# A change to a kernel

A Trainium2 kernel in raw Bass. Each change is traced through the code before it is run; then its result is given, and at the end why.

## The inputs

From the reference program:

~~~python
kernel_name = 'mk_conv_preact_d2_conv_nchw256_r2_e0f8a0'
~~~

The reference program's inputs, by name, type and shape:

~~~text
x: float32 [4, 128, 32, 32]
L0_conv_w_off: float32 [27, 128, 3, 3]
L0_conv_b_off: float32 [27]
L0_conv_weight: float32 [128, 128, 3, 3]
L0_conv_bias: float32 [128]
L0_conv_gamma: float32 [128]
L0_conv_beta: float32 [128]
L1_conv_w1: float32 [128, 128, 3, 3]
L1_conv_gamma1: float32 [128]
L1_conv_beta1: float32 [128]
L1_conv_w2: float32 [128, 128, 3, 3]
L1_conv_gamma2: float32 [128]
L1_conv_beta2: float32 [128]
~~~

## The kernel

This version passes the check below. Parts that the changes do not touch are left out, as marked.

~~~python
from contextlib import ExitStack
import concourse.bass as bass
from concourse import mybir
F32 = mybir.dt.float32
F32R = mybir.dt.float32r
I32 = mybir.dt.int32
ALU = mybir.AluOpType
ACT = mybir.ActivationFunctionType
AX = mybir.AxisListType
B, C, H, W = 4, 128, 32, 32
P = 128
K = 3
TAPS = K * K
HW = H * W
OFFC = 3 * TAPS
GRP = 32
EPS = 1e-5
BIG = 512
# ... lines 19 to 22 left out
HALF = W // 2
COL0 = (0, W - WC)
PAIRS = (H + K - 1) // 2
CH = (PAIRS + 1) // 2
CHUNKS = B * CH
# ... lines 28 to 34 stand in the diff
SPECULATED = 3
RING = 2
ROWS = H + 2
PW = W + 2
TR = P // W
NT = HW // P
TILES = B * NT
def build(nc, x, w_off, b_off, wd, bias, gamma, beta, w1, g1, be1, w2, g2, be2, out):
# ... lines 43 to 47 left out
    with ExitStack() as ctx:
        def sb(name, shape, dt=F32, of=None):
            return (of or ctx).enter_context(nc.sbuf_tensor(name, shape, dt))
        def sem(name):
            return ctx.enter_context(nc.semaphore(name))
        GN0, GN8, GN1, BN1, BN2 = range(5)
        xs = sb("xs", [P, B, HW])
        xb = sb("xb", [P, B, HW])
        xhi = sb("xhi", [P, RING * ROWS, PW], F32R)
        xlo = sb("xlo", [P, RING * ROWS, PW], F32R)
        wraw = [sb(f"wraw{i}", [P, C * TAPS]) for i in range(2)]
        wdhi = sb("wdhi", [P, TAPS, P], F32R)
        wdlo = sb("wdlo", [P, TAPS, P], F32R)
        q1 = sb("q1", [P, TAPS, P], F32R)
# ... lines 62 to 68 stand in the diff
        xtt = sb("xtt", [P, 2, NT, 2, P], F32R)
        patch = sb("patch", [KW, PATCHES, 4, 2, P], F32R)
        zpad = sb("zpad", [K * W, 2 * P])
        ident = sb("ident", [P, P])
# ... lines 73 to 79 stand in the diff
        ci = sb("ci", [P, 4], I32)
        cf = sb("cf", [P, 4])
        coli = sb("coli", [P, K * WC], I32)
        rowi = sb("rowi", [P, WR], I32)
# ... lines 84 to 90 stand in the diff
        st = sb("st", [P, 5, 2 * B, 6])
        mv = sb("mv", [P, 5, B, 2])
# ... lines 93 to 95 left out
        with ExitStack() as own:
            shi = sb("shi", [KW, 2, TAPS * P], F32R, own)
            slo = sb("slo", [KW, 2, TAPS * P], F32R, own)
            vhi = sb("vhi", [P, VSLOTS, TAPS, W], F32R, own)
            vlo = sb("vlo", [P, VSLOTS, TAPS, W], F32R, own)
# ... lines 101 to 110 stand in the diff
            zany = sb("zany", [P, HW], F32, own)
            xwin = sb("xwin", [P, 2, 2, TR, W], F32R, own)
            xnt = sb("xnt", [P, HW], F32, own)
            cols = [sb(f"cols{m}", [P, NT * TR, W], F32, own) for m in range(2)]
            rows = [sb(f"rows{m}", [P, NT * TR, NT], F32, own) for m in range(2)]
            vany = sb("vany", [P, 2, 4, P], F32, own)
            sany = sb("sany", [P, 2, 4, P], F32, own)
            bxf = sb("bxf", [P, TAPS], F32, own)
            byf = sb("byf", [P, NT, TAPS * TR], F32, own)
            colf = sb("colf", [P, W], F32, own)
# ... lines 121 to 127 stand in the diff
        O_PS = PS[:, 7, 0:WROWS * W]
        Q_PS = PS[:, 2, P:P + K * P]
        FZ_PS = [PS[:, m, 0:P] for m in range(2)]
        FO_PS = [PS[:, 2 + m, 0:P] for m in range(2)]
        x_half = [sem(f"x_half{h}") for h in range(2)]
        x_in = [sem(f"x_in{b}") for b in range(B)]
        woff_in, wd_in, w1_in, w2_in, vec_in, boff_in = (
            sem(n) for n in ("woff_in", "wd_in", "w1_in", "w2_in", "vec_in", "boff_in"))
        gps, consts, dch, pads, zeroed, tabs, tab_ok = (
            sem(n) for n in ("gps", "consts", "dch", "pads", "zeroed", "tabs", "tab_ok"))
# ... lines 138 to 143 left out
        woff_t, woff_hi, woff_ok = sem("woff_t"), sem("woff_hi"), sem("woff_ok")
        wd_t, wd_hi, wd_ok = sem("wd_t"), sem("wd_hi"), sem("wd_ok")
        off_mm, off_tail, off_sum, off_t = (sem(n) for n in ("off_mm", "off_tail", "off_sum", "off_t"))
        rep_in = [sem(f"rep_in{b}") for b in range(B)]
        mask_ok, far_in, far_t, far_ok = (sem(n) for n in ("mask_ok", "far_in", "far_t", "far_ok"))
# ... lines 149 to 156 left out
        f_om, f_pos, f_xn, f_xl, f_xw, f_zmm, f_z, f_v, f_s, f_mm, f_y, f_any = (
            sem(n) for n in ("f_om", "f_pos", "f_xn", "f_xl", "f_xw", "f_zmm", "f_z", "f_v", "f_s", "f_mm", "f_y", "f_any"))
# ... lines 159 to 171 left out
        def group_sums(n, b):
            at = images(n, b)
# ... lines 174 to 207 left out
        def taps_at(n, u):
            s = 4 * (n % CH) + 2 * u
            return (K, TAPS) if s == 0 else (0, 2 * K) if s == H else (0, TAPS)
        def weights_at(m, n, part):
            v = m.rearrange("k (t p) -> k t p", p=P)
# ... lines 213 to 220 stand in the diff
        def hat_cols(n):
            return hat[:, n % HATS, TAPS * WR:HAT]
        def v_parts(n, u):
            s = 4 * (n % CH) + 2 * u
# ... lines 225 to 230 left out
            else:
                slot = s % 16
# ... lines 233 to 237 left out
        TAP_ORDER = [[K + 1] + [k for k in range(TAPS) if k != K + 1], [k for k in range(TAPS) if k != K + 1] + [K + 1]]
        def tap_rows(h, k):
            return (1 if (h, k // K) == (0, 0) else 0), H // 2 - (1 if (h, k // K) == (1, K - 1) else 0)
        def tap_out(m, h, k):
            r0, r1 = tap_rows(h, k)
            return square(m)[:, r0:r1, :]
        def tap_in(img, b, h, k):
            r0, r1 = tap_rows(h, k)
            r = b % RING * ROWS + h * (H // 2) + k // K
            return img[:, r + r0:r + r1, k % K:k % K + W]
        PARTS = ((0, 4), (4, TAPS))
        PIECES = ((8, 7), (6, 5, 4), (3, 2), (1, 0))
        def piece_at(n, place):
            m = 2 * n + place - 5
            b, r = m // (2 * CH), m % (2 * CH)
# ... lines 253 to 255 left out
            return p[0:2] if p and p[2] == len(PIECES) - 1 else None
        PIECES_SPECULATED = sum(piece_at(n, place) is not None for n in range(SPECULATED) for place in range(2))
# ... lines 258 to 263 stand in the diff
            for h in range(2):
                sp.dma_start(chunk(xs, h), chunk(x_v, h)).then_inc(x_half[h], 16)
            for b in range(1, B):
                sp.dma_start(xs[:, b, :], x_v[:, b, :]).then_inc(x_in[b], 16)
            sp.dma_start(wraw[0][:, :], w1.rearrange(flat)).then_inc(w1_in, 16)
# ... lines 269 to 275 stand in the diff
            def store_pixels(b):
# ... lines 277 to 289 stand in the diff
                    sp.wait_ge(xt_out[b], 16)
                if n >= PATCHES:
                    sp.wait_ge(v_mm, pairs_through(n - PATCHES))
                    sp.wait_ge(patch_in[n % PATCHES], patches_through(n - PATCHES))
                for m in range(2 * pairs(n)):
# ... lines 295 to 308 stand in the diff
            replicate(2)
            replicate(3)
            for n in range(PATCHES, CHUNKS):
                fetch_patches(n)
            for n in range(CHUNKS - PATCHES, CHUNKS):
                sp.wait_ge(patch_in[n % PATCHES], patches_through(n))
            for n in range(2 * B):
                if n not in ACT_STORES:
                    sp.wait_ge(out_ok[n], 1)
                    sp.dma_start(chunk(out_v, n), ychunk(n)).then_inc(out_done, 16)
            sp.wait_ge(out_done, 16 * 2 * B)
        @block.gpsimd
        def _(pool):
            g = nc.gpsimd
            g.memset(ident[:, :], 1.0).then_inc(gps, 1)
# ... lines 324 to 337 left out
            for img in (xhi, xlo):
                m = img[:, :, :].bitcast(F32)
                by_image = m.rearrange("p (b r) w -> p b r w", b=RING)
                for border in (by_image[:, :, 0, :], by_image[:, :, ROWS - 1, :], by_image[:, :, 1:ROWS - 1, 0:PW:PW - 1]):
                    g.memset(border, 0.0).then_inc(pads, 1)
# ... lines 343 to 349 stand in the diff
            g.iota(colw[:, :], [[1, W]], base=0, channel_multiplier=0).then_inc(consts, 1)
            g.iota(byi[:, :], [[TR, NT], [1, K], [0, K], [1, TR]], base=-1, channel_multiplier=0).then_inc(consts, 1)
            for i, arrived in enumerate((w1_in, w2_in)):
                pool.wait_ge(arrived, 16)
                n = C * TAPS
                for level in range(FOLDS):
                    src = wraw[i] if level == 0 else fold[i]
                    n //= 2
                    g.tensor_tensor(fold[i][:, 0:n], src[:, 0:n], src[:, n:2 * n], ALU.add).then_inc(tern_fold, 1)
                    pool.wait_ge(tern_fold, FOLDS * i + level + 1)
            def distances(n):
# ... lines 361 to 367 stand in the diff
                                om_at(n, 0).unsqueeze(3).to_broadcast([P, K, K, WR]),
                                rtab[:, :].unsqueeze(1).unsqueeze(1).to_broadcast([P, K, K, WR]), ALU.subtract).then_inc(hat_d, 1)
                g.tensor_tensor(hat_cols(n).rearrange("p (y x j) -> p y x j", y=K, x=K),
                                om_at(n, TAPS).unsqueeze(3).to_broadcast([P, K, K, WC]),
                                ctab[:, :, :].unsqueeze(1).to_broadcast([P, K, K, WC]), ALU.subtract).then_inc(hat_d, 1)
# ... lines 373 to 401 left out
        def _(pe):
# ... lines 403 to 406 left out
            for k in range(TAPS):
                last = t.transpose(PS[:, 0, k * OFFC:(k + 1) * OFFC], v[:, k, :], ident[0:OFFC, 0:OFFC])
            last.then_inc(woff_t, 1)
            def turn_deformable(m):
# ... lines 411 to 413 left out
                for k in range(K * m, K * m + K):
                    last = t.transpose(PS[:, 1 + m, (k % K) * P:(k % K + 1) * P], v[:, k, :], ident[:, :])
                last.then_inc(wd_t, 1)
            def group_mean(n, b):
# ... lines 418 to 420 left out
            def group_square(n, b):
# ... lines 422 to 428 left out
            def turn_image(b):
# ... lines 430 to 434 left out
                for k in range(NT):
                    last = t.transpose(T_PS[b % 2][:, k, :], plain(b)[:, k * P:(k + 1) * P], ident[:, :])
                last.then_inc(xt_mm, 1)
            def offset_part(b, h, part):
                if (b, h, part) == (0, 0, 0):
                    pe.wait_ge(xhi_top, 1)
                elif not part:
                    pe.wait_ge(xhi_ok, b + 1)
                else:
                    pe.wait_ge(xlo_ok, b + 1)
                if (b, h) == (1, 1):
# ... lines 446 to 460 stand in the diff
            pe.wait_ge(woff_ok, 1)
            pe.wait_ge(pads, 6)
            for part in range(2):
                for h in range(2):
# ... lines 465 to 476 stand in the diff
                    pe.wait_ge(slo_ok, 2 * n - 1 + part)
                else:
                    pe.wait_ge(xtlo_ok, B)
                m = P if pairs(n) == 2 else P // 2
                for tap in range(PARTS[part][0], min(PARTS[part][1], taps_at(n, pairs(n) - 1)[1])):
                    last = t.transpose(S_PS[:, tap * P:tap * P + m], vt[0:m, n % 2, tap, :], ident[0:m, 0:m])
                last.then_inc(s_mm, 1)
            def sample(n, u):
# ... lines 485 to 491 left out
                elif n == 0:
                    pe.wait_ge(off_sum, 2 * B)
                hi, lo = (m[:, n % 2, :].rearrange("k (t q w) -> k q t w", t=TAPS, q=4) for m in (shi, slo))
                t0, t1 = taps_at(n, u)
                for e in range(2):
                    m = 2 * u + e
                    at = (slice(None), slice(2 * u, 2 * u + 2), slice(t0, t1), slice(e * HALF, (e + 1) * HALF))
# ... lines 499 to 501 left out
                    last = t.matmul(v, patch[:, n % PATCHES, m, 1, :], hi[at], start=False, stop=True)
                last.then_inc(v_mm, 1)
            def combine(b, k, piece):
                if piece == 0:
                    pe.wait_ge(vlo_ok, pair_no(CH * b + 2 * k + 1, 1) + 1)
                    if (b, k) != (0, 0):
                        pe.wait_ge(y_ok, WGRPS * b + k)
                if piece == 1:
                    pe.wait_ge(vlo_ok, pair_no(CH * b + 2 * k + 2, 0) + 1)
                for tap in PIECES[piece]:
                    ky, kx = K - 1 - tap // K, tap % K
                    s = (WROWS * k + ky) % 16
                    hi, lo = (m[:, s:s + WROWS, tap, :] for m in (vhi, vlo))
                    w = K * ky + kx
                    t.matmul(O_PS, wdhi[:, w, :], hi, start=(tap == TAPS - 1), stop=False)
                    t.matmul(O_PS, wdhi[:, w, :], lo, start=False, stop=False)
                    last = t.matmul(O_PS, wdlo[:, w, :], hi, start=False, stop=(tap == 0))
# ... lines 519 to 525 stand in the diff
                    t.transpose(Q_PS[0:6, 0:P], tw[:, 0:6], ident[:, :]).then_inc(tern_tr, 1)
                else:
                    pe.wait_ge(tern_rd, 1)
                    t.matmul(Q_PS[:, P:P + 12], ones[0:6, :], tw[0:6, 8:20], start=True, stop=True).then_inc(tern_bc, 1)
            def turn_ternary(i):
# ... lines 531 to 534 left out
                for k in range(K):
                    last = t.transpose(Q_PS[:, k * P:(k + 1) * P], v[:, i % K * K + k, :], ident[:, :])
                last.then_inc(q_t, 1)
# ... lines 538 to 559 left out
            def slot(n):
                if n >= 0:
                    sample(n, 0)
                if piece_at(n, 0):
                    combine(*piece_at(n, 0))
                if n >= 0:
                    sample(n, 1)
                used = None
                if n >= 0 and n + 1 < CHUNKS:
                    pe.wait_ge(slo_ok, 2 * n + 4)
                    used = beside(n)
                if n + 2 < CHUNKS:
                    turn_weights_out(n + 2, 0)
                if piece_at(n, 1):
                    combine(*piece_at(n, 1))
                if n + 2 < CHUNKS:
                    if used:
                        pe.wait_ge(*used)
                    turn_weights_out(n + 2, 1)
            def conv_part(q, b, h, part, done):
                src, ready = ((xhi, xhi_ok), (xlo, xlo_ok))[part] if done is c1_mm else ((xhi, r1hi_ok), (xlo, r1lo_ok))[part]
                pe.wait_ge(ready, B + b + 1 if done is c1_mm else 2 * b + h + 1 + (h == 0))
                for i, k in enumerate(TAP_ORDER[part]):
                    last = t.matmul(tap_out(PS[:, 2 * b + h, :], h, k), q[:, k, :], tap_in(src, b, h, k),
                                    start=(i == 0 and part == 0), stop=(i == TAPS - 1 and part == 1))
                if part:
                    last.then_inc(done, 1)
            def convolutions():
# ... lines 588 to 597 left out
                        for sums, n, i in between.get((b, m - 1 if b == 0 else m), ()):
                            sums(n, i)
# ... lines 600 to 609 stand in the diff
            near = pe.value_load(fari[0:1, 0:1], min_val=0, max_val=1)
            with pe.If(near == 1):
                for n in range(SPECULATED, CHUNKS):
                    slot(n)
# ... lines 614 to 619 left out
            with pe.Else():
# ... lines 621 to 627 left out
                for b in range(B):
                    with pe.Fori(0, TAPS) as k:
# ... lines 630 to 638 left out
                        for pt in range(NT):
                            pe.wait_ge(f_z, (it + 1) * NT + 2)
                            pe.wait_ge(f_y, it * NT + pt + 1)
                            for j in range(NT):
                                if j % 4 == 0:
                                    pe.wait_ge(f_s, (it * NT + pt) * 2 + j // 4 + 1)
                                last = t.matmul(FO_PS[pt % 2], zany[:, j * P:(j + 1) * P], sany[:, j // 4, j % 4, :],
                                                start=(j == 0), stop=(j == NT - 1))
                            last.then_inc(f_mm, 1)
# ... lines 648 to 656 left out
                for part in range(2):
                    conv_part(q1, 0, 0, part, c1_mm)
                convolutions()
        @block.scalar
        def _(act):
            a = nc.scalar
# ... lines 663 to 674 stand in the diff
                    a.activation(nsm[:, n, 3, images(n, b)], nsm[:, n, 2, images(n, b)], ACT.Sqrt).then_inc(gn_std, 1)
                    return
# ... lines 677 to 682 left out
                a.activation(nsm[:, n, 3, images(n, b)], var, ACT.Sqrt, bias=eps[:, 0:1]).then_inc(gn_std, 1)
            def heads(n, b):
                act.wait_ge(gn_ok, order(n, b) + 1)
                if b >= RING:
                    act.wait_ge(off_mm if n == GN0 else c1_mm, 2 * (b - RING) + 2)
                parts = ((0, H // 2 + 1, xhi_top), (H // 2 + 1, H, xhi_ok)) if (n, b) == (GN0, 0) else ((0, H, xhi_ok),)
                for r0, r1, done in parts:
                    a.activation(inner(xhi, b)[:, r0:r1, :], square(xs[:, b, :])[:, r0:r1, :], ACT.Identity,
                                 bias=shift_of(n, b), scale=scale_of(n, b)).then_inc(done, 1)
            def whole(n, b):
                a.activation(plain(b), xs[:, b, :], ACT.Identity, bias=shift_of(n, b),
                             scale=scale_of(n, b)).then_inc(xn_ok, 1)
            def normalise_y(b):
                act.wait_ge(gn_ok, order(GN8, b) + 1)
                a.activation(plain(b), plain(b), ACT.Identity, bias=shift_of(GN8, b),
# ... lines 698 to 714 stand in the diff
                act.wait_ge(hat_d, 2 * n + 2)
                a.activation(v, v, ACT.Abs).then_inc(hat_a, 1)
                act.wait_ge(hat_a, n + 1)
                a.activation(v, v, ACT.Relu, scale=-1.0, bias=1.0).then_inc(hat_ok, 1)
            def weights_hi(n, part):
                act.wait_ge(s_mm, 2 * n + part + 1)
                if n >= 2:
                    act.wait_ge(v_mm, pairs_through(n - 2))
                a.activation(weights_at(shi[:, n % 2, :], n, part), weights_at(S_PS[:, 0:TAPS * P], n, part),
                             ACT.Copy).then_inc(shi_ok, 1)
            def sampled_hi(n, u):
# ... lines 726 to 728 left out
                for src, places in v_parts(n, u):
                    last = a.activation(places(vhi), src, ACT.Copy)
                last.then_inc(vhi_ok, 1)
# ... lines 732 to 759 left out
            def slot(n):
                if n >= 0:
                    sampled_hi(n, 0)
                if n + 4 < CHUNKS:
                    hats(n + 4)
                if ends_in(n):
                    output(*ends_in(n))
                if n in TURNS:
                    copy_weights(TURNS.index(n))
                if n >= 0:
                    sampled_hi(n, 1)
                if n + 2 < CHUNKS:
                    weights_hi(n + 2, 0)
                    weights_hi(n + 2, 1)
                beside(n)
            def finish():
# ... lines 776 to 785 left out
                for n, hi in [(1, 1), (0, 1), (1, 0)] + [(n, hi) for n in range(2, 2 * B) for hi in (1, 0)]:
# ... lines 787 to 790 left out
                    dst, src, done = ((chunk(r1, n), PS[:, n, :], r1_ok), (chunk_rows(xhi, n), square(PS[:, n, :]), r1hi_ok))[hi]
                    a.activation(dst, src, ACT.Relu, bias=shift_of(BN1, 0), scale=scale_of(BN1, 0)).then_inc(done, 1)
                root(BN2, 0)
                act.wait_ge(gn_ok, order(BN2, 0) + 1)
                for n in range(2 * B):
                    act.wait_ge(f_scaled, n + 1)
                    a.activation(ychunk(n), ychunk(n), ACT.Relu, bias=shift_of(BN2, 0)).then_inc(f_relu, 1)
# ... lines 798 to 804 left out
            for m in range(K):
                act.wait_ge(wd_t, m + 1)
                a.activation(wdhi[:, K * m:K * m + K, :], PS[:, 1 + m, 0:K * P].rearrange("p (k o) -> p k o", k=K),
                             ACT.Copy).then_inc(wd_hi, 1)
            heads(GN0, 1)
# ... lines 810 to 837 stand in the diff
                slot(n)
            act.wait_ge(far_ok, 1)
            near = act.value_load(fari[0:1, 0:1], min_val=0, max_val=1)
            with act.If(near == 1):
                for n in range(SPECULATED, CHUNKS):
                    slot(n)
# ... lines 844 to 847 left out
            with act.Else():
# ... lines 849 to 852 left out
                act.wait_ge(shi_ok, 2 * SPECULATED + 4)
# ... lines 854 to 861 stand in the diff
                    a.activation(inner(xhi, 0), square(xs[:, b, :]), ACT.Identity, bias=shift_of(GN0, b),
                                 scale=scale_of(GN0, b)).then_inc(f_xn, 1)
                    a.activation(xnt[:, :], xs[:, b, :], ACT.Identity, bias=shift_of(GN0, b),
                                 scale=scale_of(GN0, b)).then_inc(f_xn, 1)
                    with act.Fori(0, TAPS) as k:
                        it = b * TAPS + k
                        for j in range(NT):
                            act.wait_ge(f_zmm, it * NT + j + 1)
                            act.wait_ge(f_mm, it * NT)
                            a.activation(zany[:, j * P:(j + 1) * P], FZ_PS[j % 2], ACT.Copy).then_inc(f_z, 1)
# ... lines 872 to 886 left out
        def _(dve):
            d = nc.vector
            steps = [0]
            def link(ins):
                steps[0] += 1
                ins.then_inc(dch, 1)
# ... lines 893 to 899 stand in the diff
            def square_plus(out, a_, c_, scratch):
                if a_.shape[-1] == 1:
                    return d.scalar_tensor_tensor(out=out, in0=a_, scalar=a_, in1=c_, op0=ALU.mult, op1=ALU.add)
                link(d.tensor_tensor(scratch, a_, a_, ALU.mult))
                return d.tensor_tensor(out, scratch, c_, ALU.add)
# ... lines 905 to 910 left out
            def variance(n, b):
                s = small(n, b)
                if n in (BN1, BN2):
                    dve.wait_ge(gn_in, order(n, b) + 1)
                    d.tensor_scalar(s[4], mv[:, n, 0:1, 0], -1.0, None, ALU.mult)
                    d.tensor_scalar(s[7], mv[:, n, 0:1, 1], EPS, -0.5, ALU.add, ALU.mult).then_inc(gn_var, 1)
# ... lines 917 to 942 left out
            def half_stats(n, b, h):
                src = xs[:, b, :] if n != GN8 else plain(b)
                return d.bn_stats(st[:, n, 2 * b + h, :], src[:, h * BIG:(h + 1) * BIG])
            def image_stats(n, b, last=True, halves=(0, 1)):
                for h in halves:
                    if (n, b) == (GN0, 0):
                        dve.wait_ge(x_half[h], 16)
                    ins = half_stats(n, b, h)
                link(ins)
                ins = d.bn_aggr(mv[:, n, b, :], st[:, n, 2 * b:2 * b + 2, :])
# ... lines 953 to 957 left out
            def tails(n, b):
                dve.wait_ge(xn_ok, (B if n == GN1 else 0) + b + 1)
                d.tensor_tensor(inner(xlo, b), square(plain(b)), inner(xhi, b), ALU.subtract).then_inc(xlo_ok, 1)
# ... lines 961 to 998 left out
            def ternary(i):
                dve.wait_ge(tern_b, i + 1)
                d.scalar_tensor_tensor(out=wraw[i][:, :], in0=wraw[i][:, :], scalar=tw[:, 32 + i:33 + i], in1=wscr[:, :],
                                       op0=ALU.is_gt, op1=ALU.subtract).then_inc(tern_ok, 1)
            def tern_step(step):
                if step < 4:
                    weights_extreme(step)
                elif step == 4:
                    weights_sums()
                elif step == 5:
                    weights_reduce()
                elif step == 6:
                    weights_thresholds()
# ... lines 1012 to 1026 stand in the diff
                d.tensor_tensor(weights_at(slo[:, n % 2, :], n, part), weights_at(S_PS[:, 0:TAPS * P], n, part),
                                weights_at(shi[:, n % 2, :], n, part), ALU.subtract).then_inc(slo_ok, 1)
            def sampled_lo(n, u):
# ... lines 1030 to 1032 left out
                for src, places in v_parts(n, u):
                    last = d.tensor_tensor(places(vlo), src, places(vhi), ALU.subtract)
                last.then_inc(vlo_ok, 1)
# ... lines 1036 to 1066 left out
            def slot(n):
                if n >= 0:
                    sampled_lo(n, 0)
                    sums_read(n)
                    sampled_lo(n, 1)
                if n + 2 < CHUNKS:
                    weights_lo(n + 2, 0)
                    weights_lo(n + 2, 1)
                beside(n)
            def finish():
# ... lines 1077 to 1093 left out
                def conv_stats(n, done):
                    for m in range(2 * B):
                        dve.wait_ge(done, m + 1)
                        ins = d.bn_stats(st[:, n, m, :], PS[:, m, :])
# ... lines 1098 to 1103 left out
                d.tensor_scalar(chunk(r1, 0), PS[:, 0, :], scale_of(BN1, 0), shift_of(BN1, 0), ALU.mult, ALU.add).then_inc(r1_first, 1)
                dve.wait_ge(r1_first, 1)
                d.tensor_scalar(chunk(r1, 0), chunk(r1, 0), 0.0, None, ALU.max).then_inc(r1_first, 1)
                for n in range(2 * B):
                    dve.wait_ge(r1_ok, n) if n else dve.wait_ge(r1_first, 2)
                    dve.wait_ge(r1hi_ok, n + 1 + (n == 0))
                    d.tensor_tensor(chunk_rows(xlo, n), square(chunk(r1, n)), chunk_rows(xhi, n), ALU.subtract).then_inc(r1lo_ok, 1)
# ... lines 1111 to 1114 left out
                for n in range(2 * B):
                    d.scalar_tensor_tensor(out=ychunk(n), in0=PS[:, n, :], scalar=scale_of(BN2, 0), in1=chunk(r1, n),
                                           op0=ALU.mult, op1=ALU.add).then_inc(f_scaled, 1)
                for n in range(POOL_CHUNKS, 2 * B):
                    dve.wait_ge(f_relu, n + 1)
                    d.tensor_tensor(ychunk(n), ychunk(n), chunk(xs, n), ALU.add).then_inc(out_ok[n], 1)
            image_stats(GN0, 0)
# ... lines 1122 to 1129 stand in the diff
            tails(GN0, 0)
            scale_shift(GN0, 1)
            for m in range(K):
                dve.wait_ge(wd_hi, m + 1)
                d.tensor_tensor(wdlo[:, K * m:K * m + K, :], PS[:, 1 + m, 0:K * P].rearrange("p (k o) -> p k o", k=K),
                                wdhi[:, K * m:K * m + K, :], ALU.subtract).then_inc(wd_ok, 1)
# ... lines 1136 to 1145 left out
            link(d.scalar_tensor_tensor(out=cf[:, 0:1], in0=cf[:, 2:3], scalar=float(COL0[1]), in1=cf[:, 1:2],
                                        op0=ALU.mult, op1=ALU.subtract))
            d.tensor_scalar(ctab[:, :, :], ctab[:, :, :], cf[:, 0:1], None, ALU.add).then_inc(tab_ok, 1)
            d.tensor_scalar(rtab[:, :], rtab[:, :], cf[:, 3:4], None, ALU.subtract).then_inc(tab_ok, 1)
            deviation(GN0, 2)
            tails(GN0, 1)
            scale_shift(GN0, 2)
            def pixels_lo(b):
# ... lines 1154 to 1188 stand in the diff
                slot(n)
            dve.wait_ge(far_ok, 1)
            before = steps[0]
            near = dve.value_load(fari[0:1, 0:1], min_val=0, max_val=1)
            with dve.If(near == 1):
                for n in range(SPECULATED, CHUNKS):
                    slot(n)
                finish()
# ... lines 1197 to 1203 stand in the diff
                d.tensor_copy(byf[:, :, :].rearrange("p t n -> p (t n)"), byi[:, :])
                d.tensor_copy(bxf[:, :], bxi[:, :])
                d.tensor_copy(colf[:, :], colw[:, :]).then_inc(f_pos, 1)
                dve.wait_ge(f_pos, 2)
                d.tensor_scalar(bxf[:, :], bxf[:, :], cf[:, 1:2], None, ALU.add)
                d.tensor_scalar(rowj[:, :], colf[:, 0:NT], float(TR), cf[:, 2:3], ALU.mult, ALU.add).then_inc(f_pos, 1)
                dve.wait_ge(f_pos, 3)
                for b in range(B):
# ... lines 1212 to 1218 left out
                    d.tensor_copy(m_, o[:, :, 2 * TAPS:OFFC, :]).then_inc(f_pos, 1)
# ... lines 1220 to 1230 left out
                for b in range(B):
# ... lines 1232 to 1234 left out
                    with dve.Fori(0, TAPS) as k:
                        it = b * TAPS + k
                        done = [0]
                        def step(ins):
# ... lines 1239 to 1249 left out
                        at = (slice(None), slice(b * NT, (b + 1) * NT), bass.ds(k * TR, TR))
# ... lines 1251 to 1307 left out
~~~

## The check

Each version is built for the chip and then run in the instruction-level simulator with its race detector on. The run must end, and the outputs must be finite and agree with the reference within bounds. A version can fail by a data race, a semaphore race, a deadlock, NaN or inf, wrong values, a read of memory that it has not written, or a refusal by the build. The simulator fills memory that was never written with NaN and refuses most reads of bytes that still belong to an earlier tile. The race detector takes semaphore waits and drains, with what follows from them, as order. Queue order serves between TensorE's matmuls and transposes, except in the row-tile case below; on another engine it does not order a compute instruction's write after an earlier compute instruction's read, whatever the distance. It also counts as data races, when nothing orders them, two engines on one PSUM bank and 32-partition quadrant, reads included; two matmuls from different row tiles of one tiling mode into one bank and quadrant; and two Pool instructions in which different Q7 cores both read or both write the same 16 partitions, the cores being counted from each operand's start partition. A wait on an engine's compute instruction covers its earlier compute instructions. Most reads of SBUF or PSUM bytes last written under another tensor's name are refused, padding included.

## Change 1, to the kernel above

~~~diff
--- before.py
+++ after.py
@@ -28,7 +28,7 @@
 HAT = TAPS * (WR + WC)
 HATS = 4
 PATCHES = 4
-OMROWS = 4 * CH
+STACK = 3 * GRP
 VSLOTS = 18
 WROWS = 8
 WGRPS = H // WROWS
@@ -62,7 +62,7 @@
         with ExitStack() as own:
             wscr = sb("wscr", [P, C * TAPS], F32, own)
         q2 = sb("q2", [P, TAPS, P], F32R)
-        omr = sb("omr", [P, B, OMROWS, GRP])
+        omr = sb("omr", [P, B, K + 1, CH, GRP])
         hat = sb("hat", [P, HATS, HAT])
         rowm = sb("rowm", [P, 2, TAPS, WR])
         vt = sb("vt", [P, 2, TAPS, KW])
@@ -73,7 +73,7 @@
         g32 = sb("g32", [P, P])
         g16 = sb("g16", [P, P])
         ones = sb("ones", [P, P])
-        boffc = sb("boffc", [GRP, 1])
+        boffc = sb("boffc", [STACK, 1])
         warm = sb("warm", [GRP, 1])
         eps = sb("eps", [P, 1])
         vec = sb("vec", [P, 8])
@@ -84,7 +84,7 @@
         ctab = sb("ctab", [P, K, WC])
         rtab = sb("rtab", [P, WR])
         fari = sb("fari", [1, 1], I32)
-        far = sb("far", [GRP, B + 2])
+        far = sb("far", [P, B + 2])
         bxi = sb("bxi", [P, TAPS], I32)
         byi = sb("byi", [P, NT * TAPS * TR], I32)
         colw = sb("colw", [P, W], I32)
@@ -101,10 +101,9 @@
         with ExitStack() as own:
             sb("gap", [P, 2, 2, TAPS * P], F32, own)
             woff_raw = sb("woff_raw", [OFFC, C * TAPS], F32, own)
-            woffT = sb("woffT", [P, TAPS, P], F32R, own)
+            woffT = sb("woffT", [P, 2, K, STACK], F32R, own)
             wd_raw = sb("wd_raw", [P, C * TAPS], F32, own)
-            omt = sb("omt", [GRP, 2, BIG], F32, own)
-            omh = sb("omh", [GRP, 2, BIG], F32, own)
+            omc = sb("omc", [STACK, 2, ROWS * W], F32, own)
         with ExitStack() as own:
             omu = sb("omu", [P, B * H, GRP], F32, own)
             px, py, mask = (sb(n, [P, TILES, TAPS * TR], F32, own) for n in ("px", "py", "mask"))
@@ -121,7 +120,8 @@
             rowj = sb("rowj", [P, NT], F32, own)
         r1 = sb("r1", [P, B, HW])
         PS = ctx.enter_context(nc.psum_tensor("PS", [P, 2 * B, BIG], F32))
-        OFF_PS = [PS[:, 4 + m, :] for m in range(4)]
+        OFF_PS = [PS[0:STACK, 4 + m, :] for m in range(4)]
+        OM_PS = [PS[:, 4 + m, 0:4 * STACK].rearrange("p (j y c) -> p j y c", j=4, y=K) for m in range(4)]
         T_PS = [PS[:, 2 * m:2 * m + 2, :].rearrange("p a (k c) -> p (a k) c", c=P) for m in range(2)]
         S_PS = PS[0:KW, 0:3, :].rearrange("p a n -> p (a n)")
         V_PS = [PS[:, 3 + 2 * u:5 + 2 * u, 0:2 * TAPS * HALF] for u in range(2)]
@@ -213,8 +213,8 @@
             t0, t1 = PARTS[part]
             return v[:, t0:t1, :] if pairs(n) == 2 else v[:, t0:min(t1, 2 * K), 0:P // 2]
         def om_at(n, ch):
-            at = 4 * (n % CH) * GRP + ch + 2 * K
-            m = omr[:, n // CH, :, :].rearrange("p j c -> p (j c)")[:, at:at + K * (GRP - K)]
+            at = (n % CH) * GRP + ch + 2 * K
+            m = omr[:, n // CH, :, :, :].rearrange("p y j c -> p (y j c)")[:, at:at + K * (CH * GRP - K)]
             return m.rearrange("p (y c) -> p y c", y=K)[:, :, 0:K]
         def hat_rows(n):
             return hat[:, n % HATS, 0:TAPS * WR]
@@ -258,6 +258,9 @@
         assert PIECES_SPECULATED == 1
         TERN = SPECULATED
         TURNS = [TERN + m for m in (11, 12, 13, 14, 15, 20)]
+        woff_sum = PS[:, 0, 0:TAPS * OFFC].rearrange("p (y x o) -> p x y o", y=K, x=K)
+        def woff_part(lo):
+            return woffT[:, lo, :, :].rearrange("p x (y g) -> p x y g", y=K)[:, :, :, 0:OFFC]
         block = ctx.enter_context(nc.Block())
         @block.sync
         def _(sp):
@@ -269,7 +272,7 @@
             sp.dma_start(wraw[1][:, :], w2.rearrange(flat)).then_inc(w2_in, 16)
             for i, v in enumerate((bias, gamma, beta, g1, be1, g2, be2)):
                 sp.dma_start(vec[:, i:i + 1], v.rearrange("(c a) -> c a", a=1)).then_inc(vec_in, 16)
-            sp.wait_ge(pads, 9)
+            sp.wait_ge(pads, 10)
             for b in range(B + 1):
                 r = b * (H + K) * W
                 sp.dma_start(xt[r:r + K * W, :], zpad[:, :]).then_inc(zpad_out, 16)
@@ -277,13 +280,12 @@
                 sp.wait_ge(xtlo_ok, b + 1)
                 sp.dma_start(pixels(b), xtt[:, b % 2, :, :, :].rearrange("p k a c -> p k (a c)").bitcast(F32)).then_inc(xt_out[b], 16)
             def replicate(b):
-                sp.wait_ge(off_t, 2 * b + 2)
                 sp.wait_ge(mask_ok, b + 1)
-                for q in range(1, 4):
-                    j = max(0, 2 - q)
-                    n = H + 2 - q - j
-                    sp.dma_start(omr[q * GRP:(q + 1) * GRP, b, j:j + n, :],
-                                 omr[0:GRP, b, j + q:j + q + n, :]).then_inc(rep_in[b], 16)
+                for ky in range(1, K):
+                    for src, dst, j in ((0, ky * GRP, 0), (P - ky * GRP, 0, 1)):
+                        n = P - ky * GRP if j == 0 else ky * GRP
+                        sp.dma_start(omr[dst:dst + n, b, K - 1 - ky, j:j + H // 4, :],
+                                     omr[src:src + n, b, K - 1, 0:H // 4, :]).then_inc(rep_in[b], 16)
             def fetch_patches(n):
                 b = n // CH
                 if n % CH == 0:
@@ -295,14 +297,14 @@
                     r, c = b * (H + K) + 4 * (n % CH) + 2 * (m // 2), COL0[m % 2]
                     sp.dma_start(patch[:, n % PATCHES, m, :, :].rearrange("p a c -> p (a c)").bitcast(F32),
                                  xt_rows[r:r + WR, c:c + WC, :]).then_inc(patch_in[n % PATCHES], 16)
+            store_pixels(0)
             replicate(0)
-            store_pixels(0)
-            store_pixels(1)
             sp.wait_ge(zpad_out, 16 * (B + 1))
             fetch_patches(0)
+            store_pixels(1)
             fetch_patches(1)
+            replicate(1)
             store_pixels(2)
-            replicate(1)
             fetch_patches(2)
             fetch_patches(3)
             store_pixels(3)
@@ -343,7 +345,8 @@
             g.iota(ci[:, 0:1], [[0, 1]], base=0, channel_multiplier=1).then_inc(tabs, 1)
             g.iota(coli[:, :], [[-1, K], [1, WC]], base=1, channel_multiplier=0).then_inc(tabs, 1)
             g.iota(rowi[:, :], [[1, WR]], base=-2, channel_multiplier=0).then_inc(tabs, 1)
-            for border in (omr[:, :, 0:2, :], omr[:, :, H - 1:OMROWS, :], zpad[:, :]):
+            for border in (omr[:, :, :, 0:CH:CH - 1, :].rearrange("p b y j c -> p (b y) j c"), omc[:, :, 0:W],
+                           omc[:, :, (H + 1) * W:ROWS * W], zpad[:, :]):
                 g.memset(border, 0.0).then_inc(pads, 1)
             g.memset(ones[:, :], 1.0).then_inc(consts, 1)
             g.iota(bxi[:, :], [[0, K], [1, K]], base=-1, channel_multiplier=0).then_inc(consts, 1)
@@ -361,7 +364,7 @@
                 if n == 0:
                     pool.wait_ge(tab_ok, 2)
                 if n % CH == 0:
-                    pool.wait_ge(rep_in[n // CH], 48)
+                    pool.wait_ge(rep_in[n // CH], 64)
                 if n >= HATS:
                     pool.wait_ge(vt_ok, n - HATS + 1)
                 g.tensor_tensor(hat_rows(n).rearrange("p (y x r) -> p y x r", y=K, x=K),
@@ -446,15 +449,29 @@
                     pe.wait_ge(gn_var, order(GN0, 2) + 1)
                 if b >= 2:
                     pe.wait_ge(off_sum, 2 * b + h - 3)
-                for i, k in enumerate(TAP_ORDER[part]):
-                    last = t.matmul(tap_out(OFF_PS[(2 * b + h) % 4], h, k), woffT[:, k, :], tap_in((xhi, xlo)[part], b, h, k),
-                                    start=(i == 0 and part == 0), stop=(i == TAPS - 1 and part == 1))
+                r = b % RING * ROWS + 1 + h * (H // 2)
+                for kx, lo in PASSES[part]:
+                    last = t.matmul(OFF_PS[(2 * b + h) % 4], woffT[:, lo, kx, :], (xhi, xlo)[part][:, r:r + H // 2, kx:kx + W],
+                                    start=(part, lo, kx) == (0, 0, 0), stop=(part, kx) == (1, K - 1))
                     for sums, n, at in SUMS.get((b, h, part), ()):
-                        if i == at:
+                        if (kx, lo) == at:
                             sums(GN0, n)
                 if part:
                     last.then_inc(off_mm, 1)
-            SUMS = {(0, 0, 0): ((group_mean, 1, 2), (group_square, 1, 6)), (0, 1, 1): ((group_mean, 2, 2), (group_square, 2, 6))}
+            PASSES = [[(kx, lo) for lo in range(2) for kx in range(K)], [(kx, 0) for kx in range(K)]]
+            def turn_offsets(b):
+                if b == 0:
+                    pe.wait_ge(pads, 10)
+                pe.wait_ge(off_tail, 2 * b + 2)
+                for j in range(H // 4):
+                    for ky in range(K):
+                        at = slice(ky * GRP, ky * GRP + GRP)
+                        last = t.transpose(OM_PS[(2 * b + j // 4) % 4][:, j % 4, ky, :],
+                                           omc[at, b % 2, (4 * j + ky) * W:(4 * j + ky) * W + P], ident[at, at])
+                    if j % 4 == 3:
+                        last.then_inc(off_t, 1)
+            SUMS = {(0, 0, 0): ((group_mean, 1, (2, 0)), (group_square, 1, (2, 1))),
+                    (0, 0, 1): ((group_mean, 2, (2, 0)),), (0, 1, 1): ((group_square, 2, (2, 0)),)}
             def offset_conv(b, h):
                 for part in range(2):
                     offset_part(b, h, part)
@@ -465,12 +482,14 @@
                     offset_part(0, h, part)
             turn_image(0)
             offset_conv(1, 0)
+            turn_offsets(0)
+            offset_conv(1, 1)
             turn_image(1)
-            offset_conv(1, 1)
+            offset_conv(2, 0)
             turn_image(2)
-            offset_conv(2, 0)
+            turn_offsets(1)
+            offset_conv(2, 1)
             turn_image(3)
-            offset_conv(2, 1)
             def turn_weights_out(n, part):
                 pe.wait_ge(vt_ok, n + 1)
                 if n:
@@ -519,7 +538,7 @@
                 last.then_inc(o_mm, 1)
             def far_turn():
                 pe.wait_ge(far_in, 1)
-                t.transpose(PS[0:1, 2, P:P + GRP], far[:, B:B + 1], ident[0:GRP, 0:GRP]).then_inc(far_t, 1)
+                t.transpose(PS[0:1, 2, P:2 * P], far[:, B:B + 1], ident[:, :]).then_inc(far_t, 1)
             def tern_sums(step):
                 if step == 0:
                     pe.wait_ge(tern_in, 1)
@@ -600,10 +619,12 @@
                 for b in range(B):
                     for m in range(4):
                         conv_part(q2, b, m // 2, m % 2, c2_mm)
+            offset_conv(3, 0)
+            turn_offsets(2)
             slot(-2)
-            offset_conv(3, 0)
+            offset_conv(3, 1)
             slot(-1)
-            offset_conv(3, 1)
+            turn_offsets(3)
             for n in range(SPECULATED):
                 slot(n)
             pe.wait_ge(far_ok, 1)
@@ -663,12 +684,11 @@
             act.dma_start(woff_raw[:, :], w_off.rearrange(flat)).then_inc(woff_in, 16)
             act.dma_start(wd_raw[:, :], wd.rearrange(flat)).then_inc(wd_in, 16)
             act.wait_ge(zeroed, 2)
-            act.dma_start(boffc[0:OFFC, :], b_off.rearrange("(c a) -> c a", a=1)).then_inc(boff_in, 16)
+            act.dma_start(boffc[GRP:GRP + OFFC, :], b_off.rearrange("(c a) -> c a", a=1)).then_inc(boff_in, 16)
             a.activation(warm[:, :], warm[:, :], ACT.Sqrt)
             act.wait_ge(zeroed, 4)
             act.wait_ge(woff_t, 1)
-            a.activation(woffT[:, :, 0:OFFC], PS[:, 0, 0:TAPS * OFFC].rearrange("p (k o) -> p k o", k=TAPS),
-                         ACT.Copy).then_inc(woff_hi, 1)
+            a.activation(woff_part(0), woff_sum, ACT.Copy).then_inc(woff_hi, 1)
             def root(n, b):
                 if n in (GN8, GN1):
                     act.wait_ge(gn_var, order(n, b) + 1)
@@ -698,17 +718,21 @@
                              scale=scale_of(GN8, b)).then_inc(y_norm, 1)
             def tail(n):
                 act.wait_ge(off_mm, n + 1)
-                if n >= 2:
-                    act.wait_ge(off_sum, n - 1)
-                a.activation(omt[:, n % 2, :], OFF_PS[n % 4][GRP:2 * GRP, :], ACT.Copy).then_inc(off_tail, 1)
+                b, h = n // 2, n % 2
+                if n == 0:
+                    act.wait_ge(boff_in, 16)
+                if b >= 2 and h == 0:
+                    act.wait_ge(off_t, 2 * (b - 2) + 2)
+                a.activation(omc[:, b % 2, (1 + h * (H // 2)) * W:(1 + (h + 1) * (H // 2)) * W], OFF_PS[n % 4],
+                             ACT.Identity, bias=boffc[:, 0:1]).then_inc(off_tail, 1)
             def pixels_hi(b):
                 act.wait_ge(xt_mm, b + 1)
                 if b >= 2:
                     act.wait_ge(xt_out[b - 2], 16)
                 a.activation(xtt[:, b % 2, :, 0, :], T_PS[b % 2], ACT.Copy).then_inc(xthi_ok, 1)
             def masks(b):
-                act.wait_ge(off_t, 2 * b + 2)
-                v = omr[0:GRP, b, 2:2 + H, 2 * TAPS:OFFC]
+                act.wait_ge(off_sum, 2 * b + 2)
+                v = omr[:, b, K - 1, 0:H // 4, 2 * TAPS:OFFC]
                 a.activation(v, v, ACT.Sigmoid).then_inc(mask_ok, 1)
             def hats(n):
                 v = hat[:, n % HATS, :]
@@ -810,28 +834,28 @@
             whole(GN0, 1)
             root(GN0, 2)
             tail(0)
+            tail(1)
             pixels_hi(0)
-            tail(1)
             heads(GN0, 2)
+            tail(2)
             whole(GN0, 2)
             masks(0)
-            tail(2)
+            tail(3)
             pixels_hi(1)
-            tail(3)
             heads(GN0, 3)
             whole(GN0, 3)
             hats(0)
+            tail(4)
+            pixels_hi(2)
             masks(1)
-            pixels_hi(2)
-            tail(4)
+            tail(5)
             hats(1)
             pixels_hi(3)
-            tail(5)
+            tail(6)
             slot(-2)
             masks(2)
-            tail(6)
+            tail(7)
             slot(-1)
-            tail(7)
             masks(3)
             act.wait_ge(vec_in, 7 * 16)
             for n in range(SPECULATED):
@@ -854,8 +878,10 @@
                 act.wait_ge(slo_ok, 2 * SPECULATED + 4)
                 act.wait_ge(vlo_ok, pairs_through(SPECULATED - 1))
                 for q in range(4):
-                    a.activation(omu[q * GRP:(q + 1) * GRP, :, :].rearrange("p (b h) c -> p b (h c)", b=B),
-                                 omr[0:GRP, :, 2:2 + H, :].rearrange("p b h c -> p b (h c)"), ACT.Copy).then_inc(f_om, 1)
+                    for r in range(4):
+                        a.activation(omu[q * GRP:(q + 1) * GRP, :, :].rearrange("p (m r) c -> p m r c", r=4)[:, :, r, :]
+                                     .rearrange("p (b j) c -> p b j c", b=B),
+                                     omr[r * GRP:(r + 1) * GRP, :, K - 1, 0:H // 4, :], ACT.Copy).then_inc(f_om, 1)
                 act.sem_inc(f_z, 2)
                 for b in range(B):
                     act.wait_ge(f_xw, b * TAPS * NT * 2) if b else None
@@ -893,7 +919,7 @@
                 dve.wait_ge(dch, steps[0])
             d.memset(warm[:, :], 0.0).then_inc(zeroed, 1)
             d.memset(boffc[:, :], 0.0).then_inc(zeroed, 1)
-            d.memset(woffT[:, :, :].bitcast(F32), 0.0).then_inc(zeroed, 1)
+            d.memset(woffT[:, :, :, :].bitcast(F32), 0.0).then_inc(zeroed, 1)
             d.memset(eps[:, :], EPS).then_inc(zeroed, 1)
             def small(n, b):
                 return [nsm[:, n, i, images(n, b)] for i in range(10)]
@@ -1012,15 +1038,15 @@
                 elif step < 11:
                     (below, ternary)[(step - 7) % 2]((step - 7) // 2)
             def largest(b):
-                dve.wait_ge(off_t, 2 * b + 2)
-                ins = d.tensor_reduce(far[:, b:b + 1], omr[0:GRP, b, 2:2 + H, 0:2 * TAPS], AX.XY, ALU.max,
+                dve.wait_ge(off_sum, 2 * b + 2)
+                ins = d.tensor_reduce(far[:, b:b + 1], omr[:, b, K - 1, 0:H // 4, 0:2 * TAPS], AX.XY, ALU.max,
                                       apply_absolute_value=True)
                 if b == B - 1:
                     link(ins)
                     d.tensor_reduce(far[:, B:B + 1], far[:, 0:B], AX.X, ALU.max).then_inc(far_in, 1)
             def reach():
                 dve.wait_ge(far_t, 1)
-                link(d.tensor_reduce(far[0:1, B + 1:B + 2], PS[0:1, 2, P:P + GRP], AX.X, ALU.max))
+                link(d.tensor_reduce(far[0:1, B + 1:B + 2], PS[0:1, 2, P:2 * P], AX.X, ALU.max))
                 d.tensor_scalar(fari[0:1, 0:1], far[0:1, B + 1:B + 2], float(REACH), None, ALU.is_le).then_inc(far_ok, 1)
             def weights_lo(n, part):
                 dve.wait_ge(shi_ok, 2 * n + part + 1)
@@ -1122,8 +1148,7 @@
             deviation(GN0, 0)
             scale_shift(GN0, 0)
             dve.wait_ge(woff_hi, 1)
-            d.tensor_tensor(woffT[:, :, GRP:GRP + OFFC], PS[:, 0, 0:TAPS * OFFC].rearrange("p (k o) -> p k o", k=TAPS),
-                            woffT[:, :, 0:OFFC], ALU.subtract).then_inc(woff_ok, 1)
+            d.tensor_tensor(woff_part(1), woff_sum, woff_part(0), ALU.subtract).then_inc(woff_ok, 1)
             dve.wait_ge(x_in[1], 16)
             image_stats(GN0, 1)
             deviation(GN0, 1)
@@ -1154,35 +1179,28 @@
                 dve.wait_ge(xthi_ok, b + 1)
                 d.tensor_tensor(xtt[:, b % 2, :, 1, :], T_PS[b % 2], xtt[:, b % 2, :, 0, :], ALU.subtract).then_inc(xtlo_ok, 1)
             def offsets(n):
-                dve.wait_ge(off_tail, n + 1)
-                if n >= 2:
-                    dve.wait_ge(off_t, n - 1)
-                d.scalar_tensor_tensor(out=omh[:, n % 2, :], in0=OFF_PS[n % 4][0:GRP, :], scalar=boffc[:, 0:1],
-                                       in1=omt[:, n % 2, :], op0=ALU.add, op1=ALU.add).then_inc(off_sum, 1)
-                dve.wait_ge(off_sum, n + 1)
-                r = 2 + n % 2 * (H // 2)
-                d.transpose(omr[0:GRP, n // 2, r:r + H // 2, :].rearrange("p h c -> p (h c)"),
-                            omh[:, n % 2, :]).then_inc(off_t, 1)
-            dve.wait_ge(boff_in, 16)
-            dve.wait_ge(pads, 9)
+                dve.wait_ge(off_t, n + 1)
+                d.tensor_reduce(omr[:, n // 2, K - 1, 4 * (n % 2):4 * (n % 2) + 4, 0:OFFC],
+                                OM_PS[n % 4][:, :, :, 0:OFFC].rearrange("p j y c -> p j c y"), AX.X, ALU.add).then_inc(off_sum, 1)
+            dve.wait_ge(pads, 10)
+            pixels_lo(0)
             offsets(0)
-            pixels_lo(0)
             offsets(1)
             tails(GN0, 2)
+            largest(0)
+            pixels_lo(1)
+            tails(GN0, 3)
+            pixels_lo(2)
             offsets(2)
-            pixels_lo(1)
             offsets(3)
-            tails(GN0, 3)
-            largest(0)
-            pixels_lo(2)
+            largest(1)
+            pixels_lo(3)
             offsets(4)
-            pixels_lo(3)
             offsets(5)
-            largest(1)
+            largest(2)
             slot(-2)
-            largest(2)
+            slot(-1)
             offsets(6)
-            slot(-1)
             offsets(7)
             largest(3)
             for n in range(SPECULATED):
@@ -1197,7 +1215,7 @@
                 near_steps = steps[0]
             with dve.Else():
                 steps[0] = before
-                dve.wait_ge(f_om, 4)
+                dve.wait_ge(f_om, 16)
                 d.tensor_scalar(ci[:, 1:2], ci[:, 0:1], 5, None, ALU.logical_shift_right).then_inc(f_pos, 1)
                 dve.wait_ge(f_pos, 1)
                 d.tensor_copy(cf[:, 2:3], ci[:, 1:2])
~~~

### Trace

1. The hunks in order.
 - Constants: `OMROWS` goes; `STACK = 96`.
 - `omr` becomes `[P, B, 4, 9, 32]`; `boffc` grows to 96 partitions and `far` to 128.
 - `woffT` becomes `[P, 2, K, STACK]`; `omt` and `omh` go; `omc [96, 2, 1088]` comes.
 - `OFF_PS` takes 96 partitions of banks 4 to 7; `OM_PS` views the same banks with 384 columns.
 - `om_at` has a new flat index. `woff_sum` and `woff_part` are added.
 - Sync: pads count 10, `replicate` with four DMAs per image, reordered stores.
 - Pool: four border memsets, `rep_in` 64.
 - PE: offset convolution by kx, `turn_offsets`, new order, `far_turn` over 128 partitions.
 - ACT: bias at partition 32, `tail` into `omc`, masks on 128 partitions, sixteen `f_om` copies.
 - DVE: `offsets` is a reduce from `OM_PS`, plus new waits and order.

2. Size and index of `omr`. PAIRS = 34//2 = 17, so CH = 9. The old size was 4·36·32·4 = 18432 B, the new one 4·4·9·32·4 = 18432 B. `om_at` starts at 32(n%9)+ch+6 and steps 288−3 = 285 per y. The last case, n%9 = 8 and ch = 18, ends at 256+24+855 = 1135, below 1152. Slot y then reads channel ch+6−3y, the ky = 2−y row, and `replicate` fills slot K−1−ky. These agree.

3. `replicate`: for ky = 1, partitions 0..95 go to 32..127 at the same j, and 96..127 go to 0..31 at j+1. For ky = 2 the split is 64 and 64. Row 4j+q−ky lands in quadrant q, as required. Four DMAs at 16 make 64, equal to `pool.wait_ge(rep_in[n // CH], 64)`. No stale count remains there.

4. Pads: six borders of xhi and xlo plus the four of `omr`, `omc` (two) and `zpad` give 10. Sync, DVE and `turn_offsets(0)` all wait for 10. DVE writes j 0..7 of slot 2 only after that wait, so the memset of j = 0 comes first.

5. Convolution arithmetic. Each kx multiplies rows r..r+15 from padded row 1+16h, giving partition 32ky+o for input row y. `omc` keeps this at padded row 1+y. The transpose reads `(4j+ky)*W` for 128 elements, input rows 4j+ky−1 to 4j+ky+2, the right ones for output rows 4j..4j+3. At j = 7, ky = 2 it ends at 30·32+128 = 1088, the buffer's end. Bias sits only in the ky = 1 group, whose row is always real. Passes: hi·hi, hi·lo, then lo·hi; start on the first and stop on `(1, 2)`. Values hold.

6. Bank reuse. Does convolution n = 4 overwrite bank 4 before its reader is done? It waits `off_sum` 2·2+0−3 = 1, which follows the reduce of n = 0 and so its transposes. n = 5 waits 2, n = 7 waits 4. The transposes overwrite a bank only after `off_tail` 2b+2, so ACT has read it. `omc` slot 0 is rewritten by tail(4) after `off_t` 2. These orders close.

7. Queues. PE `turn_offsets(0)` needs `off_tail` 2, and ACT issues tail(0) and tail(1) before waiting on masks. DVE does `pixels_lo(0)` first; its `xthi_ok` comes after tail(1), whose `off_mm` precedes. For b = 2, PE waits `off_tail` 6, given by tail(5), before ACT's slot(-2). For b = 3 it waits 8, and tail(7) stands before slot(-1) on ACT, after masks(2), which needs `off_sum` 6. DVE has issued offsets(5) before slot(-2). No cycle shows in printed lines.

8. The transposes inside `turn_offsets`. For b = 0, j = 0:
 - ky = 0 reads `omc[0:32, 0, 0:128]` with `ident[0:32, 0:32]` and writes bank 4, partitions 0..127, columns 0..31.
 - ky = 1 reads `omc[32:64, ...]` with `ident[32:64, 32:64]` and writes bank 4, partitions 0..127, columns 32..63.
 - ky = 2 reads partitions 64..95 and writes columns 64..95 of the same bank.

 Is queue order enough? Operand start partitions fix the row position in the array (the Trainium skill, "TensorE: Matmul & The Clock Gate"), so these are row tiles 0, 32 and 64 of the 32-row mode. All three write all four quadrants of bank 4. No wait stands between them; the only increment, on `off_t`, comes at j%4 == 3. The Trainium skill, "PSUM — Partial Sum Buffer", says two TensorE writes from different row tiles into one bank × quadrant raise a collision, disjoint columns included for any two accesses it measured on one bank. The check says queue order does not serve across row tiles and calls this pair a race. For j = 1, ky = 0 follows ky = 2 in bank 4 too; a middle trip, j = 4, does the same in bank 5; b = 3, j = 7 does it in bank 7. Nothing closes it.

9. Could the earlier code share this pattern? `woff` turns read 54 partitions from 0, `wd` turns 128, and the ternary matmul 6 from 0: all start at row 0. The new `omc[at]` starts of 32 and 64 are the difference.

10. Written bytes of `omr`. The reduce writes channels `0:OFFC`, 27 of 32, while the removed `d.transpose` filled all 32. `replicate` copies `:`, all 32 channels, at j 0..7 of slot 2; the memset reached only j = 0 and 8. At j = 1, channels 27..31 have no writer in the printed lines. The DMA therefore reads five unwritten words per position. This is a second fault, later in time: the DMA follows `mask_ok`, `off_sum` and `off_t`, so it follows the transposes of step 8.

11. Other operands. `far` at 128 partitions gives a [1,128] transpose in bank 2, columns 128..255, matching `PS[0:1, 2, P:2 * P]`. Sixteen `f_om` increments meet `dve.wait_ge(f_om, 16)`. The reduce has one PSUM input and an SBUF output, legal on VectorE. `boffc` is zeroed before the DMA by `zeroed` 2.

12. Weighing. The row-tile conflict is met on every schedule at the first `turn_offsets(0)`, from its second transpose on. The unwritten channels come afterwards and would give a read fault if the first did not stop the run. The forecast is a data race on PSUM bank 4 between transposes of different row tiles.

Verdict before the run: it fails with a data race (chance of passing: 4 in 100).

### Result

The version failed with a data race.

~~~text
PsumBankConflict: PSUM bank conflict (core 0): PE WRITE(PS) and the earlier PE WRITE(PS) both use PSUM bank 4, partitions 0-31, and nothing orders them: the earlier instruction is PE instruction #60 and engine PE is only synchronized with PE instructions through #42. PSUM collision: two Tensor Engine matmuls from different row tiles (stationary operands at SBUF partitions 0 and 32, tiling mode 32x128) write the same PSUM bank quadrant (partitions 0-127 and 0-127) without ordering. The PE array runs different row tiles of one tiling mode concurrently; on trn2 this is NRT error 1004 (PSUM_COLLISION) at 4 or more fp32 columns per matmul and silently wrong sums at 1-2 columns.
Prior Instruction I-826 :  PE Matmult wait:S[off_tail]>=2 out=[dt.float32@PS_set+2048:[[4096, 128], [1, 32]]] in=[dt.float32@ident_set:[[128, 32], [1, 32]], dt.float32@omc_set:[[2176, 32], [1, 128]]] start_tensor_calc=True stop_tensor_calc=True is_transpose=True tile_size=(32, 128) tile_position=(0, 0) 
Current Instruction I-827 :  PE Matmult out=[dt.float32@PS_set+2080:[[4096, 128], [1, 32]]] in=[dt.float32@ident_set+4128:[[128, 32], [1, 32]], dt.float32@omc_set+69664:[[2176, 32], [1, 128]]] start_tensor_calc=True stop_tensor_calc=True is_transpose=True tile_size=(32, 128) tile_position=(32, 0) 
~~~

## Trying a fix

Step 8 found it: PE I-826 and I-827, `omc` row tiles 0 and 32, both write bank 4 without order. A repair needs one row tile: a 96-row matmul whose `ident` columns select group `ky`. Step 10's unwritten `omr` channels 27 to 31 are mended by a full-width reduce.

~~~diff
--- before.py
+++ after.py
@@ -467,6 +467,7 @@
                     for ky in range(K):
                         at = slice(ky * GRP, ky * GRP + GRP)
-                        last = t.transpose(OM_PS[(2 * b + j // 4) % 4][:, j % 4, ky, :],
-                                           omc[at, b % 2, (4 * j + ky) * W:(4 * j + ky) * W + P], ident[at, at])
+                        last = t.matmul(OM_PS[(2 * b + j // 4) % 4][:, j % 4, ky, :],
+                                        omc[:, b % 2, (4 * j + ky) * W:(4 * j + ky) * W + P], ident[0:STACK, at],
+                                        start=True, stop=True)
                     if j % 4 == 3:
                         last.then_inc(off_t, 1)
@@ -1181,6 +1182,6 @@
             def offsets(n):
                 dve.wait_ge(off_t, n + 1)
-                d.tensor_reduce(omr[:, n // 2, K - 1, 4 * (n % 2):4 * (n % 2) + 4, 0:OFFC],
-                                OM_PS[n % 4][:, :, :, 0:OFFC].rearrange("p j y c -> p j c y"), AX.X, ALU.add).then_inc(off_sum, 1)
+                d.tensor_reduce(omr[:, n // 2, K - 1, 4 * (n % 2):4 * (n % 2) + 4, :],
+                                OM_PS[n % 4].rearrange("p j y c -> p j c y"), AX.X, ALU.add).then_inc(off_sum, 1)
             dve.wait_ge(pads, 10)
             pixels_lo(0)
~~~

All `turn_offsets` writes now start at row 0, so queue order serves. `off_tail` and `pads` already cover the 96 rows, and the unused columns of `woffT` and `boffc` are zero, so each product and all 32 reduced channels are finite. Counts and sizes stay. The risks are fp32 matmul rounding, and a race or wait cycle among left-out lines that the first stop hid. Passing is more likely than not. Chance of passing: 72 in 100.

The patched version passed the check.

The pass confirms the cause and that the values hold through fp32 matmuls; the patched version was not run on a chip. The patch cures the fault: every write of `turn_offsets` shares one row position, and no wait is added. It gives up the transpose mode, not the stacking by ky. "A repair needs one row tile" is too strong: waits on the transposes between row tiles would also do. The reduce hunk was not tested alone.

## Why change 1 failed

The deciding rule is in the check: queue order serves between TensorE's matmuls and transposes, except across row tiles of one tiling mode in one bank and quadrant. Before the change the offsets were turned on VectorE, by `d.transpose`, and the printed TensorE operands started at row 0, so queue order was enough.

A chip can be expected to meet the same collision. The Trainium skill's PSUM page records error 1004 for this pair at 4 or more fp32 columns. This kernel on a chip: not run.

The trace in hindsight. The forecast was right, by the true cause. Step 8 decided it. Step 9 is false in "`woff` turns read 54 partitions from 0": `OFFC = 3 * TAPS` is 27, and the start at 0 still holds. Step 8 also overstates its page in "disjoint columns included for any two accesses it measured": the disjoint-column cases there pair different engines, while the row-tile measurement is separate. The message settles disjoint columns here, since its two outputs start 32 columns apart. Step 8 is also loose on j = 4: its ky = 0 is the first of these transposes in bank 5, since the ky = 2 before it (j = 3) wrote bank 4, so the conflict in bank 5 begins with its ky = 1. Step 10's "five unwritten words per position" holds for j 1 to 7 only, since the memset wrote j = 0. The second fault, step 10's unwritten channels 27..31, was never shown by a run, because the first fault stopped the failing version earlier. The patched version has not got it: its reduce writes all 32 channels. Step 7's freedom from a cycle was claimed for printed lines only, and the passing run met no deadlock in the patched version.

To carry over. When a change slices TensorE operands at different start partitions, list the row tile, PSUM bank and partitions of each write. Wherever two row tiles of one tiling mode write one bank and quadrant, next to each other in the queue or not, look for a wait or an explicit drain that orders them.
